# A change to a kernel

A Trainium2 kernel in raw Bass for eight cores. Each change is traced through the code before it is run; then its result is given, and at the end why.

## The inputs

From the reference program:

~~~python
kernel_name = 'mk_sandwich_d1_jaxref_2048_e48b06'
def setup_inputs(seed: int = 0):
    np.random.seed(seed)
    _w = jnp.asarray
    def _L0_attn_setup():
        import jax, jax.numpy as jnp
        import numpy as np
        DIM = 2048
        N_HEADS = 32
        N_KV_HEADS = 8
        HEAD_DIM = DIM // N_HEADS
        ROPE_BASE = 10000.0
        BATCH = 2
        SEQ = 2048
        def _rope_cos_sin(seq_len, dtype=jnp.float32):
            inv_freq = 1.0 / ROPE_BASE ** (jnp.arange(0, HEAD_DIM, 2, dtype=jnp.float32) / HEAD_DIM)
            pos = jnp.arange(seq_len, dtype=jnp.float32)
            freqs = pos[:, None] * inv_freq[None, :]
            return (jnp.cos(freqs).astype(dtype), jnp.sin(freqs).astype(dtype))
        def _apply_rope(x, cos, sin):
            cos = cos[None, None, :, :]
            sin = sin[None, None, :, :]
            x_even = x[..., ::2]
            x_odd = x[..., 1::2]
            rot_even = x_even * cos - x_odd * sin
            rot_odd = x_even * sin + x_odd * cos
            out = jnp.stack((rot_even, rot_odd), axis=-1)
            return out.reshape(x.shape)
        key = jax.random.key(seed)
        ks = jax.random.split(key, 5)
        s = 0.02
        return {'x': jax.random.normal(ks[0], (BATCH, SEQ, DIM), dtype=jnp.float32), 'wq': jax.random.normal(ks[1], (DIM, N_HEADS * HEAD_DIM), dtype=jnp.float32) * s, 'wk': jax.random.normal(ks[2], (DIM, N_KV_HEADS * HEAD_DIM), dtype=jnp.float32) * s, 'wv': jax.random.normal(ks[3], (DIM, N_KV_HEADS * HEAD_DIM), dtype=jnp.float32) * s, 'wo': jax.random.normal(ks[4], (DIM, DIM), dtype=jnp.float32) * s}
    _L0_attn_in = _L0_attn_setup()
    def _L0_ffn_setup():
        import jax, jax.numpy as jnp
        import numpy as np
        ZERO_POINT = 128.0
        def _dequant(wq, scale):
            return (wq.astype(jnp.float32) - ZERO_POINT) * scale[:, None]
        key = jax.random.key(seed)
        ks = jax.random.split(key, 7)
        H, I = (2048, 8192)
        B, S = (2, 2048)
        hidden_state = jax.random.normal(ks[0], (B, S, H), dtype=jnp.float32)
        gate_w = jax.random.randint(ks[1], (I, H), 0, 256, dtype=jnp.int32)
        up_w = jax.random.randint(ks[2], (I, H), 0, 256, dtype=jnp.int32)
        down_w = jax.random.randint(ks[3], (H, I), 0, 256, dtype=jnp.int32)
        gate_scale = jax.random.uniform(ks[4], (I,), dtype=jnp.float32) * 0.02
        up_scale = jax.random.uniform(ks[5], (I,), dtype=jnp.float32) * 0.02
        down_scale = jax.random.uniform(ks[6], (H,), dtype=jnp.float32) * 0.02
        return {'hidden_state': hidden_state, 'gate_w': gate_w, 'gate_scale': gate_scale, 'up_w': up_w, 'up_scale': up_scale, 'down_w': down_w, 'down_scale': down_scale}
    _L0_ffn_in = _L0_ffn_setup()
    _d = {
        "L0_attn_x": _L0_attn_in["x"],
        "L0_attn_wq": _L0_attn_in["wq"],
        "L0_attn_wk": _L0_attn_in["wk"],
        "L0_attn_wv": _L0_attn_in["wv"],
        "L0_attn_wo": _L0_attn_in["wo"],
        "L0_ffn_gate_w": _L0_ffn_in["gate_w"],
        "L0_ffn_gate_scale": _L0_ffn_in["gate_scale"],
        "L0_ffn_up_w": _L0_ffn_in["up_w"],
        "L0_ffn_up_scale": _L0_ffn_in["up_scale"],
        "L0_ffn_down_w": _L0_ffn_in["down_w"],
        "L0_ffn_down_scale": _L0_ffn_in["down_scale"],
    }
    _x0 = _d["L0_attn_x"]
    _d["L0_attn_x"] = jax.random.normal(jax.random.fold_in(jax.random.key(seed), 1), (4, 2048, 2048), dtype=_x0.dtype)
    del _x0
    return _d
~~~

## The kernel

This version passes the check below. Parts that the changes do not touch are left out, as marked.

~~~python
import ml_dtypes
import numpy as np
from collections import namedtuple
from contextlib import ExitStack
import concourse.bass as bass
import concourse.mybir as mybir
from concourse.bass_utils import run_bass_kernel_spmd
F32 = mybir.dt.float32
BF16 = mybir.dt.bfloat16
I32 = mybir.dt.int32
AX = mybir.AxisListType.X
OP = mybir.AluOpType
ACT = mybir.ActivationFunctionType
DIM = 2048
SEQ = 2048
HD = 64
EPS = 1e-5
KB = 1024
NX = 16
NP = 8
NG = 8
XS = 3
FS = 5
NK = 5
KR = 2
OSTART = 259
LAG = 3
PS = 5
QOFF = 13
NST = 32 * 9
QSTART = [0, 4, 9, 13, 18, 22, 27, 31]
BOUND = 8
DS = 8
NIB = 64
NGRP = 62
WB = 3
HS = 40
NSP = (NIB - HS) // 4
PRODUCTS = {1: ("u", "S1", "E1"), 2: ("t", "S2", "-B11"), 3: ("t", "A11", "B12-B22"),
            4: ("e", "A22", "B21-B11"), 5: ("e", "S5", "-B22"), 6: ("t", "S6", "E2"),
            7: ("u", "S7", "E3")}
ORDER = [3, 4, 1, 2, 5, 7, 6]
COPIES = [3, 4, 1, 2, 5]
ORDER0 = [4, 1, 7, 3, 5, 2, 6]
COPIES0 = [4, 1, 3, 5, 2]
AFTER = {2: 3, 5: 4, 7: 1, 6: 2}
def _bank_pieces():
    def piece(cc, ch, off):
        s = max((cc // 2) * 128 + 64 * (cc % 2), ch * 512)
        return (cc, s, (ch + 1) * 512 - s, off)
    lo = [[piece(0, 0, 0)],
          [piece(1, 0, 0), piece(7, 0, 448)],
          [piece(2, 0, 0), piece(6, 0, 384)],
          [piece(3, 0, 0), piece(5, 0, 320)],
          [piece(4, 0, 256)]]
    hi = [[piece(8, 1, 0)],
          [piece(9, 1, 0), piece(15, 1, 448)],
          [piece(10, 1, 0), piece(14, 1, 384)],
          [piece(11, 1, 0), piece(13, 1, 320)],
          [piece(12, 1, 256)]]
    full = [[piece(cc, 1, 0)] for cc in range(8)]
    return [(lo[0], lo[1]), (lo[2], lo[3]), (lo[4], full[0]),
            (full[1], hi[0]), (full[2], hi[1]), (full[3], hi[2]),
            (full[4], hi[3]), (hi[4], full[5]), (full[6], full[7])]
STEPS = _bank_pieces()
STEP_COLS = [(0, 1024), (0, 1024), (256, 1024), (0, 1024), (0, 1024), (0, 1024),
             (0, 1024), (256, 1024), (0, 1024)]
STEP_MASKS = [[(0, 512, 2), (960, 64, 1)], [(0, 512, 2), (384, 448, 2)], [(256, 64, 1)],
              [(512, 64, 1)], [(512, 448, 2)], [(512, 384, 2)], [(512, 320, 2)],
              [(256, 64, 1)], []]
MASKED_STEPS = sum(1 for m in STEP_MASKS if m)
def masks_through(i):
    h, s = divmod(i, 9)
    return h * MASKED_STEPS + sum(1 for m in STEP_MASKS[:s + 1] if m)
class Ctx:
    pass
class Chain:
    def __init__(self, e, sem):
        self.e, self.sem, self.n = e, sem, 0
    def inc(self, ins):
        ins.then_inc(self.sem, 1)
        self.n += 1
    def wait(self):
        self.e.wait_ge(self.sem, self.n)
SEMS = """eye_in ones_in const_in wo_inA wo_inB dsc_in gs_in out_st
eye_rdy ln_mv ln_nm ln_rstd ln_nmr ln_done own_cp xt_tr xt_ev k_mm v_mm k_rd k_rot v_ev kt_tr kt_ev
kn_rdy kn_t kn_diag kn_b q_mm q_rd q2_rdy c_rdy q_rot
s_mm exp_done mask_done pv_mm den_rdy att_done
o_mm o_ev o_mv o_rstd x2_add x2_mv x2_rstd l3_done
wz g_mm u_mm silu_done h_done wz_d
zp_rdy b_rdy w_z w_prep prod copied c_pool c_dve hr_in
d_mm y_mm y_ev y_mv y_rstd yr_done xr_done out_add
self_dve self_act self_pool""".split()
GROUPS = [("x_in", XS), ("wk_in", 4), ("wv_in", 4), ("wq_in", 2), ("q_in", 2), ("xo_in", 2), ("x2_st", 2), ("xt_in", 2), ("l3_in", 2),
          ("x2_in", NP), ("wc_in", 2), ("w_in", WB),
          ("hs_st", NSP), ("wd_in", DS)]
Sems = namedtuple("Sems", SEMS + [n for n, _ in GROUPS])
def build_nc():
    nc = bass.Bass("TRN2", target_bir_lowering=False)
    c = Ctx()
    c.nc = nc
    din = lambda name, shape, dt: nc.dram_tensor(name, list(shape), dt, kind="ExternalInput").ap()
    c.xb = din("xb", [SEQ, DIM], F32)
    c.xown = din("xown", [1024, DIM], F32)
    c.wq_p = din("wq_p", [NG, 128, 4096], F32)
    c.wk_p = din("wk_p", [4, 128, 2048], F32)
    c.wv_p = din("wv_p", [4, 128, 2048], F32)
    c.wo_p = din("wo_p", [4, 128, 8192], F32)
    c.wg_p = din("wg_p", [64, 128, 2048], I32)
    c.wu_p = din("wu_p", [64, 128, 2048], I32)
    c.wd_p = din("wd_p", [4, 16, 128, 2048], I32)
    c.gsc = din("gsc", [128, 64], F32)
    c.usc = din("usc", [128, 64], F32)
    c.dsc = din("dsc", [1, 2048], F32)
    c.qcos = din("qcos", [128, 256], F32)
    c.qsin = din("qsin", [128, 256], F32)
    c.kcos = din("kcos", [128, 512], F32)
    c.ksin = din("ksin", [128, 512], F32)
    c.mask = din("mask", [128, 64], BF16)
    c.eye = din("eye", [128, 128], F32)
    c.ones = din("ones", [1, 16384], BF16)
    c.out = nc.dram_tensor("out", [1024, DIM], F32, kind="ExternalOutput").ap()
    c.x2scr = nc.dram_tensor("x2scr", [1024, DIM], F32).ap()
    c.hscr = nc.dram_tensor("hscr", [NSP, 128, 4096], BF16).ap()
    with ExitStack() as top:
        one = lambda n: top.enter_context(nc.semaphore(n))
        c.s = Sems(*[one(n) for n in SEMS],
                   *[[one(f"{n}{k}") for k in range(m)] for n, m in GROUPS])
        sb = lambda name, shape, dt: top.enter_context(nc.sbuf_tensor(name, shape, dt))
        END = 206976
        slab = sb("slab", [128, END // 2], BF16)
        def vb(off, cols, parts=128):
            return slab[0:parts, off // 2:off // 2 + cols]
        def vf(off, cols, parts=128):
            return slab[0:parts, off // 2:off // 2 + 2 * cols].bitcast(F32)
# ... lines 136 to 139 left out
        c.xown_t = vb(88 * KB, 16384)
        c.xt = [vf((120 + 8 * i) * KB, 2048) for i in range(XS)]
        c.l1 = [vb((144 + 4 * i) * KB, 2048) for i in range(2)]
        c.attT = vb(120 * KB, 16384)
        c.wq = [vb((152 + 8 * i) * KB, 4096) for i in range(2)]
# ... lines 145 to 147 left out
        c.p = [vb((184 + 2 * i) * KB, 1024) for i in range(PS)]
        c.kcos_s = vf(188 * KB, 512)
        c.ksin_s = vf(190 * KB, 512)
        c.kt4 = [vf((194 + i) * KB, 256) for i in range(4)]
        c.rden = vf(194 * KB, 1024)
# ... lines 153 to 180 left out
        c.nmr = sb("nmr", [128, 2], F32)
        c.negm = sb("negm", [128, 2], F32)
        c.qt4 = sb("qt4", [128, 512], F32)
        c.gsc_s = c.qt4[:, 0:64]
        c.usc_s = c.qt4[:, 64:128]
        c.ystat = c.qt4[:, 128:320]
        c.zpv = c.qt4[:, 320:321]
        c.qcos_s = sb("qcos_s", [128, 256], F32)
        c.qsin_s = sb("qsin_s", [128, 256], F32)
        c.eye_f = sb("eye_f", [128, 128], F32)
        c.qsq = c.eye_f[:].bitcast(BF16)
        c.eye_b = sb("eye_b", [128, 128], BF16)
        c.mask_s = sb("mask_s", [128, 64], BF16)
        c.stat6 = sb("stat6", [128, 24], F32)
        c.mv = sb("mv", [128, 4], F32)
        c.lnt = sb("lnt", [128, 2], F32)
        c.rstd = sb("rstd", [128, 2], F32)
        c.epsv = sb("epsv", [128, 1], F32)
        c.knm = sb("knm", [128, 8], F32)
# ... lines 200 to 203 left out
        c.ps = [top.enter_context(nc.psum_tensor(n, [128, 1024], F32))
# ... lines 205 to 207 left out
        def _(e):
            sp_program(c, e)
        @c.block.gpsimd
        def _(e):
            pool_program(c, e)
        @c.block.tensor
        def _(e):
            pe_program(c, e)
        @c.block.scalar
        def _(e):
            act_program(c, e)
        @c.block.vector
        def _(e):
            dve_program(c, e)
    return nc
def bank(c, i, n=1, parts=128):
    return c.ps[i // 2][0:parts, (i % 2) * 512:(i % 2 + n) * 512]
def wait_xt(c, e, t):
    if t < NK:
        e.wait_ge(c.s.xt_ev, t + 1)
    else:
        e.wait_ge(c.s.xt_in[t % 2], 16 * ((t - NK) // 2 + 1))
def wait_l3(c, e, p):
    for k in range(2):
        e.wait_ge(c.s.l3_in[k], 16 * ((p - k) // 2 + 1))
def k_bank(t):
    return [2, 3, 7, 5, 2][t] if t < NK else 2 + t % 2
def q_bank(g, p):
    return [7, 7, 7, 0, 1, 3, 0, 1][p] if g == 0 else 6 + p % 2
def q_slot(g, p):
    return 36 * (g - 1) - QOFF + QSTART[p]
UNITS = [(0, 0), (1, 0), (0, 1), (1, 1)]
DBANK = [0, 1, 2, 3, 7, 4, 5, 6]
ICG = list(range(NSP, 16)) + list(range(NSP))
def hblock(c, ib):
    k = ib if ib < HS else ib - HS
    return c.hslot[:, k * 1024:(k + 1) * 1024]
def hdown(c, ib):
    return c.hback[:, ib * 1024:(ib + 1) * 1024] if ib < 4 * NSP else hblock(c, ib)
def order(n):
    return ORDER if n else ORDER0
def copies(n):
    return COPIES if n else COPIES0
def chain_bank(n, name):
    return 4 * (n % 2) + "etu".index(name)
RESULTS = [(1, 0, 2), (0, 1, 3), (0, 0, 4), (1, 1, 1)]
def last_pv(h, ch):
    return h * 9 + (2 if ch == 0 else 8)
def sp_program(c, e):
    s = c.s
    def xt(t):
        e.wait_ge(s.ln_done, t + 1)
        if t == NK:
            e.wait_ge(s.wq_in[0], 16)
        e.wait_ge(s.v_mm, t - FS + 1)
        if t >= NK + FS:
            e.wait_ge(s.own_cp, t - NK - FS + 1)
        e.dma_start_transpose(out=c.fm[t % FS].rearrange("p (d o) -> p d o", d=16),
                              in_=c.l1[t % 2]).then_inc(s.xt_in[t % 2], 16)
    for t in range(NX):
        if t == NK:
            e.wait_ge(s.wv_in[2], 16)
        if t >= XS:
            e.wait_ge(s.ln_done, t - XS + 1)
        e.dma_start(out=c.xt[t % XS], in_=c.xb[t * 128:(t + 1) * 128, :]).then_inc(s.x_in[t % XS], 16)
        if t == 0:
            e.dma_start(out=c.eye_f[:], in_=c.eye).then_inc(s.eye_in, 16)
        if t == XS:
            e.dma_start(out=c.kcos_s, in_=c.kcos).then_inc(s.const_in, 16)
            e.dma_start(out=c.ksin_s, in_=c.ksin).then_inc(s.const_in, 16)
        if t == NK:
            e.dma_start(out=c.kT[64:65, :], in_=c.ones).then_inc(s.ones_in, 16)
            e.dma_start(out=c.qcos_s[:], in_=c.qcos).then_inc(s.const_in, 16)
            e.dma_start(out=c.qsin_s[:], in_=c.qsin).then_inc(s.const_in, 16)
            e.dma_start(out=c.mask_s[:], in_=c.mask).then_inc(s.const_in, 16)
        if t - XS >= NK:
            xt(t - XS)
    for t in range(NX - XS, NX):
        xt(t)
    for g in range(NG):
        if g >= 2:
            e.wait_ge(s.s_mm, 36 * (g - 1))
        elif g == 0:
            e.wait_ge(s.own_cp, NX - NK)
            e.wait_ge(s.wq_in[1], 16)
        for hf in range(2):
            e.wait_ge(s.q_rot, g * 2 + hf + 1)
            e.dma_start_transpose(out=c.qT128[g % 2][:, hf * 2048:(hf + 1) * 2048].rearrange("p (a t) -> p a t", a=16),
                                  in_=c.qrot[g][:, hf].rearrange("p h t r -> p (h t r)")).then_inc(s.q_in[hf], 16)
    for hf in range(2):
        e.wait_ge(s.q_in[hf], 16 * NG)
    e.dma_start(out=c.xo[0], in_=c.xown[0:128, :]).then_inc(s.xo_in[0], 16)
    e.wait_ge(s.pv_mm, NST)
    e.dma_start(out=c.xo[1], in_=c.xown[128:256, :]).then_inc(s.xo_in[1], 16)
    for p in range(NP):
        e.wait_ge(s.x2_add, p + 1)
        e.dma_start(out=c.x2scr[p * 128:(p + 1) * 128, :], in_=c.ap[p % 2]).then_inc(s.x2_st[p % 2], 16)
        if p + 2 < NP:
            e.dma_start(out=c.xo[p % 2], in_=c.xown[(p + 2) * 128:(p + 3) * 128, :]).then_inc(s.xo_in[p % 2], 16)
        e.wait_ge(s.l3_done, p + 1)
        e.dma_start_transpose(out=c.ln3.rearrange("p (d o) -> p d o", d=16)[:, :, p * 128:(p + 1) * 128],
                              in_=c.l3[p % 2]).then_inc(s.l3_in[p % 2], 16)
    for k in range(NSP):
        e.wait_ge(s.h_done, 8 * (k + 1))
        e.dma_start(out=c.hscr[k], in_=c.hslot[:, k * 4096:(k + 1) * 4096]).then_inc(s.hs_st[k], 16)
    e.wait_ge(s.prod, 7 * NGRP)
    for k in range(NSP):
        e.wait_ge(s.hs_st[k], 16)
        e.dma_start(out=c.hback[:, k * 4096:(k + 1) * 4096], in_=c.hscr[k]).then_inc(s.hr_in, 16)
    e.wait_ge(s.h_done, 2 * NIB)
    e.dma_start(out=c.dsc_b, in_=c.dsc.partition_broadcast(128)).then_inc(s.dsc_in, 16)
    e.wait_ge(s.x2_st[0], 4 * 16)
    e.wait_ge(s.x2_st[1], 4 * 16)
# ... lines 321 to 324 left out
    for p in range(NP):
        for hf in range(2):
# ... lines 327 to 330 left out
            e.dma_start(out=c.out[p * 128:(p + 1) * 128, hf * 1024:(hf + 1) * 1024],
                        in_=c.x2r[p][:, hf * 1024:(hf + 1) * 1024]).then_inc(s.out_st, 16)
    e.wait_ge(s.out_st, 2 * NP * 16)
def pool_program(c, e):
    s = c.s
    for k in range(4):
        e.dma_start(out=c.wk[:, k * 2048:(k + 1) * 2048], in_=c.wk_p[k]).then_inc(s.wk_in[k], 16)
    e.wait_ge(s.x_in[(NK - 2) % XS], 16 * ((NK - 2) // XS + 1))
    for k in range(4):
        e.dma_start(out=c.wv[:, k * 2048:(k + 1) * 2048], in_=c.wv_p[k]).then_inc(s.wv_in[k], 16)
    def wq_load(g):
        if g >= 2:
            e.wait_ge(s.q_mm, (g - 1) * NP)
        e.dma_start(out=c.wq[g % 2], in_=c.wq_p[g]).then_inc(s.wq_in[g % 2], 16)
    def own(t):
        wait_xt(c, e, t)
        e.tensor_copy(out=c.xown_t.rearrange("p (d o) -> p d o", d=16)[:, :, t * 64:(t + 1) * 64],
                      in_=c.fm[t % FS].rearrange("p (d o) -> p d o", d=16)[:, :, 0:64]).then_inc(s.own_cp, 1)
    wq_load(0)
    for t in range(NK, NX):
        own(t)
    def wo_part(k):
        cols = slice((k % 2) * 4096, (k % 2 + 1) * 4096)
        e.dma_start(out=c.wo[k // 2][:, cols], in_=c.wo_p[k // 2, :, cols]).then_inc(s.wo_inA, 16)
    def wo_load():
        e.wait_ge(s.q_mm, NG * NP)
        e.wait_ge(s.q_in[1], 16 * NG)
        for k in range(2, 4):
            e.dma_start(out=c.wo[k], in_=c.wo_p[k]).then_inc(s.wo_inB, 16)
        e.dma_start(out=c.wc[0], in_=c.wg_p[0]).then_inc(s.wc_in[0], 16)
        e.dma_start(out=c.wc[1], in_=c.wu_p[0]).then_inc(s.wc_in[0], 16)
    def masks(i):
        st = i % 9
        if not STEP_MASKS[st]:
            return
        e.wait_ge(s.exp_done, i + 1)
        for first, dist, n in STEP_MASKS[st]:
            view = c.pview(i % PS, first, dist, n)
            ins = e.tensor_tensor(out=view, in0=view,
                                  in1=c.mask_s[:, None, :].broadcast_to((128, n, 64)), op=OP.mult)
        ins.then_inc(s.mask_done, 1)
    wq_load(1)
    e.wait_ge(s.const_in, 80)
    for i in range(NST):
        masks(i)
        for g in range(2, NG):
            if i == 36 * (g - 2) + 2:
                wq_load(g)
        for k in range(4):
            if i == 36 * (k + 2) + 13:
                wo_part(k)
        if i == 36 * (NG - 1) + 3:
            wo_load()
    def group_load(n):
        w = c.wg_p if n % 2 == 0 else c.wu_p
        for k in range(2):
            e.dma_start(out=c.wraw[n % WB][k], in_=w[2 + 2 * (n // 2) + k]).then_inc(s.w_in[n % WB], 16)
    e.wait_ge(s.s_mm, NST)
    e.dma_start(out=c.wc[2], in_=c.wg_p[1]).then_inc(s.wc_in[1], 16)
    e.dma_start(out=c.wc[3], in_=c.wu_p[1]).then_inc(s.wc_in[1], 16)
    group_load(0)
    e.wait_ge(s.q_rot, NG * 2)
    e.dma_start(out=c.gsc_s, in_=c.gsc).then_inc(s.gs_in, 16)
    e.dma_start(out=c.usc_s, in_=c.usc).then_inc(s.gs_in, 16)
    e.wait_ge(s.o_mm, 32)
    group_load(1)
    own = Chain(e, s.self_pool)
    def sums(n):
        cp, at = c.cp[n % 2], copies(n)
        e.wait_ge(s.copied, 5 * n + 1 + max(at.index(3), at.index(4)))
        own.inc(e.tensor_tensor(out=cp[3], in0=cp[3], in1=cp[4], op=OP.add))
        e.wait_ge(s.copied, 5 * n + 1 + at.index(2))
        own.wait()
        e.tensor_tensor(out=cp[2], in0=cp[3], in1=cp[2], op=OP.subtract).then_inc(s.c_pool, 1)
        e.wait_ge(s.copied, 5 * n + 1 + at.index(5))
        e.wait_ge(s.c_pool, 2 * n + 1)
        e.tensor_tensor(out=cp[3], in0=cp[3], in1=cp[5], op=OP.subtract).then_inc(s.c_pool, 1)
    def down_load(gi):
        e.dma_start(out=c.wd[gi % DS], in_=c.wd_p[gi // 16, ICG[gi % 16]]).then_inc(s.wd_in[gi % DS], 16)
# ... lines 410 to 428 left out
def pe_program(c, e):
    s = c.s
    def xt_tr(t):
        e.wait_ge(s.ln_done, t + 1)
        if t >= 1:
            e.wait_ge(s.xt_ev, t)
        for dm in range(16):
            ins = e.transpose(bank(c, 0, 2).bitcast(BF16)[:, dm * 128:(dm + 1) * 128],
                              c.l1[t % 2][:, dm * 128:(dm + 1) * 128], c.eye_b[:])
        ins.then_inc(s.xt_tr, 1)
    def k_mm(t):
        wait_xt(c, e, t)
        if t >= NK - 1:
            e.wait_ge(s.k_rd, (1, 2, 5)[t - NK + 1] if t < NK + 2 else t - 1)
        for dm in range(16):
            if t == 0 and dm % 4 == 0:
                e.wait_ge(s.wk_in[dm // 4], 16)
            ins = e.matmul(bank(c, k_bank(t)), c.fm[t % FS][:, dm * 128:(dm + 1) * 128],
                           c.wk[:, dm * 512:(dm + 1) * 512], start=(dm == 0), stop=(dm == 15))
        ins.then_inc(s.k_mm, 1)
    def v_mm(t):
        if t == 1:
            e.wait_ge(s.k_rd, 4)
        if t >= 2:
            e.wait_ge(s.v_ev, t - 1)
        for dm in range(16):
            if t == 0 and dm % 4 == 0:
                e.wait_ge(s.wv_in[dm // 4], 16)
            ins = e.matmul(bank(c, 4 + t % 2), c.fm[t % FS][:, dm * 128:(dm + 1) * 128],
                           c.wv[:, dm * 512:(dm + 1) * 512], start=(dm == 0), stop=(dm == 15))
        ins.then_inc(s.v_mm, 1)
    def kt_tr(t):
        e.wait_ge(s.k_rot, t + 1)
        if t >= 1:
            e.wait_ge(s.kt_ev, t)
        for h in range(8):
            ins = e.transpose(bank(c, 6, parts=64).bitcast(BF16)[:, h * 128:(h + 1) * 128],
                              c.krot[t % KR][:, h * 64:(h + 1) * 64], c.eye_b[:])
        ins.then_inc(s.kt_tr, 1)
    e.wait_ge(s.eye_rdy, 1)
    xt_tr(0)
    for t in range(NK):
        if t + 1 < NK:
            xt_tr(t + 1)
        k_mm(t)
        if t >= 3:
# ... lines 475 to 521 left out
    def scores(i):
# ... lines 523 to 528 left out
        if i < 2:
            e.wait_ge(s.ones_in, 16)
            e.wait_ge(s.kt_ev, NX)
            e.wait_ge(s.q_rd, NP)
# ... lines 533 to 562 left out
    def o_bank(p, j):
        return (p * 4 + j + 6) % 8
    def o_mm(p, j, dm):
        return e.matmul(bank(c, o_bank(p, j)), c.attT[:, dm * 1024 + p * 128:dm * 1024 + (p + 1) * 128],
                        c.wo[j][:, dm * 512:(dm + 1) * 512], start=(dm == 0), stop=(dm == 15),
                        skip_group_check=True)
    for i in range(-QOFF, NST + LAG):
# ... lines 570 to 574 left out
        if k == 0:
            e.wait_ge(s.q_rd, NG * NP)
            e.wait_ge(s.wo_inA, 64)
            e.wait_ge(s.att_done, 2 * 27 + 1)
        if 0 <= k < 28:
            o_mm(0, k // 14, k % 14)
        for g in range(1, NG):
            for p in range(NP):
                k = i - q_slot(g, p)
                if 0 <= k < 4:
                    q_mms(g, p, 4 * k, 4 * k + 4)
    e.wait_ge(s.wo_inB, 32)
    e.wait_ge(s.exp_done, NST)
    e.wait_ge(s.att_done, 60)
# ... lines 589 to 601 left out
    def gate_mm(ib, hf):
        e.wait_ge(s.wz, 2 * ib + 1)
        for dm in range(16):
            ins = e.matmul(bank(c, hf * 4 + ib % 2), c.wc[2 * ib][:, dm * 128:(dm + 1) * 128],
                           c.ln3[:, dm * 1024 + hf * 512:dm * 1024 + (hf + 1) * 512],
                           start=(dm == 0), stop=(dm == 15))
        ins.then_inc(s.g_mm, 1)
    def up_mm(ib, hf):
        e.wait_ge(s.wz, 2 * ib + 2)
        for dm in range(16):
            ins = e.matmul(bank(c, hf * 4 + 2 + ib % 2), c.wc[2 * ib + 1][:, dm * 128:(dm + 1) * 128],
                           c.ln3[:, dm * 1024 + hf * 512:dm * 1024 + (hf + 1) * 512],
                           start=(dm == 0), stop=(dm == 15))
        ins.then_inc(s.u_mm, 1)
# ... lines 616 to 626 left out
    def weight(n, name):
        a, b = c.wraw[n % WB]
        return {"A11": a[:, 0:1024], "S7": a[:, 1024:2048], "S6": b[:, 0:1024], "A22": b[:, 1024:2048],
                "S1": c.wsum[n % WB][0], "S2": c.wsum[n % WB][1], "S5": c.wsum[n % WB][2]}[name]
    def tokens(name, k):
        if name in ("E1", "E2", "E3"):
            return c.esum[int(name[1]) - 1][:, k * 512:(k + 1) * 512]
        row, col = {"-B11": (0, 0), "B12-B22": (0, 1), "B21-B11": (1, 0), "-B22": (1, 1)}[name]
        return c.ln3[:, (8 * row + k) * 1024 + col * 512:(8 * row + k) * 1024 + (col + 1) * 512]
# ... lines 636 to 655 left out
    def d_mm(hq, tt, i, ic):
        ib = 4 * ICG[i] + ic
        return e.matmul(bank(c, DBANK[tt]), hdown(c, ib)[:, tt * 128:(tt + 1) * 128],
                        c.wd[(hq * 16 + i) % DS][:, ic * 512:(ic + 1) * 512],
                        start=(i == 0 and ic == 0), stop=(i == 15 and ic == 3), skip_group_check=True)
    for hq in range(4):
        e.wait_ge(s.wz_d, hq * 16 + 1)
        for tt in range(8):
            if hq == 0 and tt == 0:
                e.wait_ge(s.copied, 5 * (NGRP - 2) + 5)
                e.wait_ge(s.c_dve, 2 * (NGRP - 2) + 2)
            elif hq == 0 and tt == 5:
                e.wait_ge(s.copied, 5 * NGRP)
                e.wait_ge(s.c_dve, 2 * NGRP)
            elif hq > 0:
                e.wait_ge(s.y_ev, (hq - 1) * 8 + tt + 1)
            for ic in range(4):
# ... lines 673 to 689 left out
                ins.then_inc(s.y_mm, 1)
        else:
            for tt in range(8):
                for i in range(8, 16):
                    if tt == 0:
                        e.wait_ge(s.wz_d, hq * 16 + i + 1)
                    for ic in range(4):
                        ins = d_mm(hq, tt, i, ic)
                ins.then_inc(s.y_mm, 1)
def _preload_set(c, e, funcs):
    from concourse.hw_specs import get_activation_tables
    for idx, fns in enumerate(get_activation_tables(c.nc.m.arch).values()):
        if all(f in fns for f in funcs):
            return e.add_instruction(mybir.InstLoadActFuncSet(
                name=c.nc.get_next_instruction_name(),
                act_func_set_id=idx, ins=[], outs=[]))
    raise ValueError(f"no activation set contains {funcs}")
def act_program(c, e):
    s = c.s
    own = Chain(e, s.self_act)
    def inv_sqrt(k):
        own.inc(e.activation(out=c.lnt[:, k:k + 1], in_=c.mv[:, 2 * k + 1:2 * k + 2], func=ACT.Ln,
                             bias=c.epsv[:, 0:1], scale=1.0))
        own.wait()
        return e.activation(out=c.rstd[:, k:k + 1], in_=c.lnt[:, k:k + 1], func=ACT.Exp,
                            bias=0.0, scale=-0.5)
    _preload_set(c, e, [ACT.Exp, ACT.Ln])
    def rstd(t):
        e.wait_ge(s.ln_mv, t + 1)
        inv_sqrt(t % 2).then_inc(s.ln_rstd, 1)
    def norm(t):
        k = t % 2
        rstd(t)
        e.wait_ge(s.ln_rstd, t + 1)
        e.wait_ge(s.ln_nm, t - NK + 1)
        e.activation(out=c.nmr[:, k:k + 1], in_=c.negm[:, k:k + 1], func=ACT.Identity, bias=0.0,
                     scale=c.rstd[:, k:k + 1]).then_inc(s.ln_nmr, 1)
        e.wait_ge(s.ln_nmr, t - NK + 1)
        if t < NK + 2:
            e.wait_ge(s.xt_tr, t - 1)
        else:
            wait_xt(c, e, t - 2)
        e.activation(out=c.l1[k], in_=c.xt[t % XS], func=ACT.Identity, bias=c.nmr[:, k:k + 1],
                     scale=c.rstd[:, k:k + 1]).then_inc(s.ln_done, 1)
    def xt_ev(t):
        e.wait_ge(s.xt_tr, t + 1)
        src = bank(c, 0, 2).bitcast(BF16)
        e.copy(out=c.fm[t % FS][:], in_=src)
        e.copy(out=c.xown_t.rearrange("p (d o) -> p d o", d=16)[:, :, t * 64:(t + 1) * 64],
               in_=src.rearrange("p (d o) -> p d o", d=16)[:, :, 0:64]).then_inc(s.xt_ev, 1)
    def v_ev(t):
        e.wait_ge(s.v_mm, t + 1)
        dst = c.v[:, t * 768:(t + 1) * 768].rearrange("p (j r) -> p j r", j=4)
        src = bank(c, 4 + t % 2).rearrange("p (j r) -> p j r", j=4)
        e.copy(out=dst[:, :, 0:64], in_=src[:, :, 0:64])
        e.copy(out=dst[:, :, 128:192], in_=src[:, :, 64:128]).then_inc(s.v_ev, 1)
    def kt_ev(t):
        e.wait_ge(s.kt_tr, t + 1)
        e.copy(out=c.kT.rearrange("p (h k) -> p h k", h=8)[0:64, :, t * 128:(t + 1) * 128],
               in_=bank(c, 6, parts=64).bitcast(BF16).rearrange("p (h k) -> p h k", h=8)).then_inc(s.kt_ev, 1)
    e.wait_ge(s.eye_rdy, 1)
    for t in range(NK):
        rstd(t)
        xt_ev(t)
    kt_ev(0)
    kt_ev(1)
    v_ev(0)
    kt_ev(2)
    norm(NK)
    v_ev(1)
    kt_ev(3)
    v_ev(2)
    kt_ev(4)
    norm(NK + 1)
    v_ev(3)
    v_ev(4)
    for t in range(NK, NX):
        if t + 2 < NX:
            norm(t + 2)
        if t > NK:
            kt_ev(t - 1)
        v_ev(t)
    kt_ev(NX - 1)
    def bound(g, hf):
        e.wait_ge(s.q2_rdy, g * 2 + hf + 1)
        own.inc(e.activation(out=c.cg[:], in_=c.cg[:], func=ACT.Ln, bias=c.epsv[:, 0:1], scale=1.0))
        own.wait()
        e.activation(out=c.cg[:], in_=c.cg[:], func=ACT.Exp, bias=0.0, scale=0.5).then_inc(s.c_rdy, 1)
    def exps(i):
        c0, c1 = STEP_COLS[i % 9]
        e.wait_ge(s.s_mm, i + 1)
        if i >= PS:
            e.wait_ge(s.pv_mm, i - PS + 1)
        e.activation(out=c.p[i % PS][:, c0:c1], in_=bank(c, 2 * (i % 2), 2)[:, c0:c1], func=ACT.Exp,
                     bias=0.0, scale=1.0).then_inc(s.exp_done, 1)
    def inv_den(h, ch):
        odd = (h // 4) % 2
        nr, dr = odd * 64, (1 - odd) * 64
        den = bank(c, 4 + ch)[dr:dr + 64, :]
        e.wait_ge(s.pv_mm, last_pv(h, ch) + 1)
        own.inc(e.activation(out=den, in_=den, func=ACT.Ln, bias=0.0, scale=1.0))
        own.wait()
        if h >= 1:
            e.wait_ge(s.att_done, 2 * (h - 1) + ch + 1)
        e.activation(out=c.rden[nr:nr + 64, ch * 512:(ch + 1) * 512], in_=den, func=ACT.Exp,
                     bias=0.0, scale=-1.0).then_inc(s.den_rdy, 1)
# ... lines 796 to 818 left out
    def zero(n):
        e.wait_ge(s.w_in[n % WB], 32 * (n // WB + 1))
        for w in c.wraw[n % WB]:
            e.activation(out=w, in_=w, func=ACT.Identity, bias=c.zpv, scale=1.0).then_inc(s.w_z, 1)
    def copy(n, k):
        m = copies(n)[k]
        e.wait_ge(s.prod, 7 * n + 1 + order(n).index(m))
        if n >= 2 and k == 0:
            e.wait_ge(s.silu_done if n % 2 == 0 else s.h_done, 4 * (n // 2) + 4)
        e.copy(out=c.cp[n % 2][m], in_=bank(c, chain_bank(n, PRODUCTS[m][0]))).then_inc(s.copied, 1)
    def silu(q, k):
        n = 2 * (q - 1)
        blk, hf, m = RESULTS[k]
        e.wait_ge(s.c_pool if k < 2 else s.c_dve, 2 * n + 1 + k % 2)
        e.wait_ge(s.h_done, 4 * (q - 1) + k + 1)
        ib = 2 * q + blk
        e.activation(out=c.gs[k], in_=c.cp[0][m], func=ACT.Silu, bias=0.0,
                     scale=c.gsc_s[:, ib:ib + 1]).then_inc(s.silu_done, 1)
    e.wait_ge(s.gs_in, 32)
    e.wait_ge(s.zp_rdy, 1)
    for u, (ib, hf) in enumerate(UNITS):
# ... lines 840 to 859 left out
        if n + 2 < NGRP:
            zero(n + 2)
    _preload_set(c, e, [ACT.Exp, ACT.Ln])
    for tt in range(NP):
        k = tt % 2
        e.wait_ge(s.y_mv, tt + 1)
        inv_sqrt(k).then_inc(s.y_rstd, 1)
        e.wait_ge(s.y_rstd, tt + 1)
        own.inc(e.activation(out=c.nmr[:, k:k + 1], in_=c.negm[:, k:k + 1], func=ACT.Identity,
                             bias=0.0, scale=c.rstd[:, k:k + 1]))
        e.wait_ge(s.x2_in[tt], 16)
        own.wait()
        for hf in range(2):
            if tt == NP - 1 and hf == 1:
                e.wait_ge(s.yr_done, 1)
            half = c.x2r[tt][:, hf * 1024:(hf + 1) * 1024]
            e.activation(out=half, in_=half, func=ACT.Identity, bias=c.nmr[:, k:k + 1],
                         scale=1.0).then_inc(s.xr_done, 1)
def dve_program(c, e):
    s = c.s
    own = Chain(e, s.self_dve)
    e.memset(c.epsv[:], EPS)
    e.memset(c.knm[:], 0.0)
    e.memset(c.v.rearrange("p (a r) -> p a r", r=192)[:, :, 64:128], 1.0)
    e.wait_ge(s.eye_in, 16)
    e.tensor_copy(out=c.eye_b[:], in_=c.eye_f[:]).then_inc(s.eye_rdy, 1)
    def stats(t):
        e.wait_ge(s.x_in[t % XS], 16 * (t // XS + 1))
        if t >= 1:
            e.wait_ge(s.ln_mv, t)
        for q in range(4):
            ins = e.bn_stats(out=c.stat6[:, q * 6:(q + 1) * 6], in_=c.xt[t % XS][:, q * 512:(q + 1) * 512])
        own.inc(ins)
        own.wait()
        if t >= NK + 2:
            e.wait_ge(s.ln_rstd, t - 1)
        e.bn_aggr(out=c.mv[:, 2 * (t % 2):2 * (t % 2) + 2], in_=c.stat6[:]).then_inc(s.ln_mv, 1)
        if t >= NK:
            e.wait_ge(s.ln_mv, t + 1)
            if t >= NK + 2:
                e.wait_ge(s.ln_nmr, t - 1 - NK)
            e.tensor_scalar(out=c.negm[:, t % 2:t % 2 + 1], in0=c.mv[:, 2 * (t % 2):2 * (t % 2) + 1],
                            scalar1=-1.0, scalar2=None, op0=OP.mult).then_inc(s.ln_nm, 1)
    def norm(t):
        k = t % 2
        e.wait_ge(s.ln_rstd, t + 1)
        if t >= 2:
            e.wait_ge(s.xt_tr, t - 1)
        e.tensor_scalar(out=c.l1[k][:], in0=c.xt[t % XS][:], scalar1=c.mv[:, 2 * k:2 * k + 1],
                        scalar2=c.rstd[:, k:k + 1], op0=OP.subtract, op1=OP.mult).then_inc(s.ln_done, 1)
    def rope(src, nh, cos, sin, tmp, dst, rd):
        sv = src.rearrange("p (h j two) -> p h j two", h=nh, two=2)
        cb = cos[:, None, :].broadcast_to((128, nh, 32))
        sb = sin[:, None, :].broadcast_to((128, nh, 32))
        own.wait()
        e.tensor_tensor(out=tmp[0], in0=sv[:, :, :, 0], in1=cb, op=OP.mult)
        e.tensor_tensor(out=tmp[1], in0=sv[:, :, :, 1], in1=sb, op=OP.mult)
        e.tensor_tensor(out=tmp[2], in0=sv[:, :, :, 0], in1=sb, op=OP.mult)
        e.tensor_tensor(out=tmp[3], in0=sv[:, :, :, 1], in1=cb, op=OP.mult).then_inc(rd[0], 1)
        e.wait_ge(rd[0], rd[1])
        e.tensor_tensor(out=dst[:, :, 0:32], in0=tmp[0], in1=tmp[1], op=OP.subtract)
        return e.tensor_tensor(out=dst[:, :, 32:64], in0=tmp[2], in1=tmp[3], op=OP.add)
    def k_rope(t):
        e.wait_ge(s.k_mm, t + 1)
        if t == 0:
            e.wait_ge(s.const_in, 32)
        if t >= KR:
            e.wait_ge(s.kt_tr, t - KR + 1)
        dst = c.krot[t % KR].rearrange("p (h r) -> p h r", h=8)
        rope(bank(c, k_bank(t)), 8, c.kcos_s[:, t * 32:(t + 1) * 32], c.ksin_s[:, t * 32:(t + 1) * 32],
             [x.rearrange("p (h j) -> p h j", h=8) for x in c.kt4], dst, (s.k_rd, t + 1)).then_inc(s.k_rot, 1)
        e.wait_ge(s.k_rot, t + 1)
        own.inc(e.tensor_tensor(out=c.ksq[:], in0=c.krot[t % KR][:], in1=c.krot[t % KR][:], op=OP.mult))
        own.wait()
        own.inc(e.reduce_sum(out=c.kn8[:], in_=c.ksq.rearrange("p (h r) -> p h r", h=8), axis=AX))
        own.wait()
        ins = e.tensor_tensor(out=c.knm[:], in0=c.knm[:], in1=c.kn8[:], op=OP.max)
        if t < NX - 1:
            own.inc(ins)
        else:
            ins.then_inc(s.kn_rdy, 1)
    def q_rope(g, p):
        e.wait_ge(s.q_mm, g * NP + p + 1)
        if g == 0 and p % 4 == 0:
            wait_xt(c, e, NX - 2 + p // 4)
        elif g == NG - 1 and p == 0:
            e.wait_ge(s.q_mm, (NG - 1) * NP)
        elif 1 <= g < NG - 1 and p % 4 == 0:
            e.wait_ge(s.q_in[p // 4], 16 * g)
        dst = c.qrot[g][:, p // 4, :, p % 4, 0:64]
        own.inc(rope(bank(c, q_bank(g, p))[:, 0:256], 4, c.qcos_s[:, p * 32:(p + 1) * 32],
                     c.qsin_s[:, p * 32:(p + 1) * 32],
                     [c.qt4[:, 128 * k:128 * (k + 1)].rearrange("p (h j) -> p h j", h=4) for k in range(4)],
                     dst, (s.q_rd, g * NP + p + 1)))
        own.wait()
        sq = (c.ksq[:, 0:256] if g == 0 and p < 4 else c.qsq).rearrange("p (h r) -> p h r", h=4)
        own.inc(e.tensor_tensor(out=sq, in0=dst, in1=dst, op=OP.mult))
        own.wait()
        own.inc(e.reduce_sum(out=c.q2[:, (p % 4) * 4:(p % 4) * 4 + 4], in_=sq, axis=AX))
    def q_norm(g, hf):
        own.wait()
        if g * 2 + hf >= 1:
            e.wait_ge(s.q_rot, g * 2 + hf)
        e.tensor_scalar(out=c.cg[:], in0=c.q2[:], scalar1=c.kmaxb[:, g:g + 1], scalar2=None,
                        op0=OP.mult).then_inc(s.q2_rdy, 1)
    def q_bound(g, hf):
        e.wait_ge(s.c_rdy, g * 2 + hf + 1)
        dst = c.qrot[g][:, hf].rearrange("p h t r -> p t h r")[:, :, :, 64]
        e.tensor_scalar(out=dst, in0=c.cg.rearrange("p (t h) -> p t h", t=4), scalar1=-1.0, scalar2=None, op0=OP.mult).then_inc(s.q_rot, 1)
    for t in range(NK):
        stats(t)
        norm(t)
    for t in range(NK - 2):
        k_rope(t)
    stats(NK)
    k_rope(NK - 2)
    for t in range(NK, NX):
        if t + 1 < NX:
            stats(t + 1)
        if t == NK:
            k_rope(NK - 1)
        elif t >= NK + 2:
            k_rope(t - 2)
    q_rope(0, 0)
    k_rope(NX - 2)
    q_rope(0, 1)
    k_rope(NX - 1)
    q_rope(0, 2)
    e.wait_ge(s.own_cp, NX - 1 - NK)
    e.memset(c.ones8[:], 1.0)
    e.wait_ge(s.kn_t, 1)
    own.inc(e.reduce_max(out=c.kc[:], in_=bank(c, 7, parts=8)[:, 0:128], axis=AX))
    own.wait()
    e.tensor_scalar(out=c.kdiag[:], in0=c.eye_f[0:8, 0:8], scalar1=c.kc[:, 0:1], scalar2=None,
                    op0=OP.mult).then_inc(s.kn_diag, 1)
    q_rope(0, 3)
    e.wait_ge(s.kn_b, 1)
    own.inc(e.tensor_copy(out=c.kmaxb[:], in_=bank(c, 7)[:, 0:8]))
    q_norm(0, 0)
    q_rope(0, 4)
    q_bound(0, 0)
    for p in range(5, NP):
        q_rope(0, p)
    q_norm(0, 1)
    q_bound(0, 1)
    def att(h, ch):
        nr = ((h // 4) % 2) * 64
# ... lines 1007 to 1019 left out
        e.tensor_tensor(out=c.attT[r0:r0 + 64, (h // 2) * 1024 + ch * 512:(h // 2) * 1024 + (ch + 1) * 512],
                        in0=bank(c, 4 + ch)[nr:nr + 64, :], in1=c.rden[nr:nr + 64, ch * 512:(ch + 1) * 512],
                        op=OP.mult).then_inc(s.att_done, 1)
    for i in range(-QOFF, NST + LAG + 1):
        for ch in range(2):
# ... lines 1025 to 1036 left out
    def aggr(k):
        own.wait()
        return e.bn_aggr(out=c.mv[:, 2 * k:2 * k + 2], in_=c.stat6[:])
    def zero_point(w):
        return e.tensor_scalar(out=w[:], in0=w[:], scalar1=-128.0, scalar2=None, op0=OP.add)
    def wz(ib):
        e.wait_ge(s.wc_in[ib], 32)
        zero_point(c.wc[2 * ib]).then_inc(s.wz, 1)
        zero_point(c.wc[2 * ib + 1]).then_inc(s.wz, 1)
    for p in range(NP):
# ... lines 1047 to 1052 left out
        e.wait_ge(s.o_rstd, p + 1)
        own.inc(e.tensor_scalar(out=a[:], in0=a[:], scalar1=c.mv[:, 0:1], scalar2=c.rstd[:, 0:1],
                                op0=OP.subtract, op1=OP.mult))
        e.wait_ge(s.xo_in[p % 2], 16 * (p // 2 + 1))
        own.wait()
# ... lines 1058 to 1064 left out
        if p >= 2:
            e.wait_ge(s.l3_in[p % 2], 16 * (p // 2))
        e.tensor_scalar(out=c.l3[p % 2][:], in0=a[:], scalar1=c.mv[:, 2:3], scalar2=c.rstd[:, 1:2],
                        op0=OP.subtract, op1=OP.mult).then_inc(s.l3_done, 1)
        if 5 <= p < 7:
            wz(p - 5)
    def wzd(gi):
        e.wait_ge(s.wd_in[gi % DS], 16 * (gi // DS + 1))
        zero_point(c.wd[gi % DS]).then_inc(s.wz_d, 1)
    def quarter(row, col):
        return c.ln3.rearrange("p (d o) -> p d o", d=16)[:, 8 * row:8 * row + 8, col * 512:(col + 1) * 512]
    def token_sum(k, x, y):
        e.tensor_tensor(out=c.esum[k].rearrange("p (d o) -> p d o", d=8), in0=quarter(*x), in1=quarter(*y),
                        op=OP.add).then_inc(s.b_rdy, 1)
    def prep(n):
        a, b = c.wraw[n % WB]
        a11, a12, a21, a22 = a[:, 0:1024], a[:, 1024:2048], b[:, 0:1024], b[:, 1024:2048]
        s1, s2, s5 = c.wsum[n % WB]
        e.wait_ge(s.w_z, 2 * n + 2)
        e.tensor_tensor(out=s1, in0=a11, in1=a22, op=OP.add)
        e.tensor_tensor(out=s2, in0=a21, in1=a22, op=OP.add)
        own.inc(e.tensor_tensor(out=s5, in0=a11, in1=a12, op=OP.add))
        own.wait()
        e.tensor_tensor(out=a12, in0=a12, in1=a22, op=OP.subtract)
        e.tensor_tensor(out=a21, in0=a21, in1=a11, op=OP.subtract).then_inc(s.w_prep, 1)
    def results(n):
        cp, at = c.cp[n % 2], copies(n)
# ... lines 1092 to 1097 left out
        if n % 2:
            q = 1 + n // 2
            for k, (blk, hf, m) in enumerate(RESULTS):
# ... lines 1101 to 1105 left out
                e.scalar_tensor_tensor(out=hblock(c, ib)[:, hf * 512:(hf + 1) * 512], in0=cp[m],
                                       scalar=c.usc_s[:, ib:ib + 1], in1=c.gs[k],
                                       op0=OP.mult, op1=OP.mult).then_inc(s.h_done, 1)
    def hidden(u):
        ib, hf = UNITS[u]
        e.wait_ge(s.silu_done, u + 1)
        e.wait_ge(s.u_mm, u + 1)
        e.scalar_tensor_tensor(out=hblock(c, ib)[:, hf * 512:(hf + 1) * 512],
                               in0=bank(c, hf * 4 + 2 + ib % 2), scalar=c.usc_s[:, ib:ib + 1],
                               in1=c.gs[u], op0=OP.mult, op1=OP.mult).then_inc(s.h_done, 1)
    e.wait_ge(s.q_rot, NG * 2)
    e.memset(c.zpv, -128.0).then_inc(s.zp_rdy, 1)
    e.wait_ge(s.gs_in, 32)
    hidden(0)
    e.wait_ge(s.x2_st[0], 64)
# ... lines 1121 to 1130 left out
    e.wait_ge(s.b_rdy, 3)
    e.tensor_tensor(out=quarter(1, 0), in0=quarter(1, 0), in1=quarter(0, 0), op=OP.subtract).then_inc(s.b_rdy, 1)
    e.wait_ge(s.b_rdy, 4)
    e.tensor_scalar(out=quarter(0, 0), in0=quarter(0, 0), scalar1=-1.0, scalar2=None, op0=OP.mult).then_inc(s.b_rdy, 1)
    hidden(3)
    e.wait_ge(s.u_mm, 4)
    e.tensor_tensor(out=quarter(0, 1), in0=quarter(0, 1), in1=quarter(1, 1), op=OP.subtract).then_inc(s.b_rdy, 1)
    e.wait_ge(s.b_rdy, 6)
    e.tensor_scalar(out=quarter(1, 1), in0=quarter(1, 1), scalar1=-1.0, scalar2=None, op0=OP.mult).then_inc(s.b_rdy, 1)
    def wzd(gi):
        e.wait_ge(s.wd_in[gi % DS], 16 * (gi // DS + 1))
        zero_point(c.wd[gi % DS]).then_inc(s.wz_d, 1)
# ... lines 1143 to 1152 left out
    def y_ev(hq, tt):
        e.wait_ge(s.y_mm, hq * 8 + tt + 1)
        e.tensor_tensor(out=c.y[tt][:, hq * 512:(hq + 1) * 512], in0=bank(c, DBANK[tt]),
                        in1=c.dsc_b[:, hq * 512:(hq + 1) * 512], op=OP.mult).then_inc(s.y_ev, 1)
    def y_stats(hq, tt):
        return e.bn_stats(out=c.ystat[:, tt * 24 + hq * 6:tt * 24 + hq * 6 + 6],
                          in_=c.y[tt][:, hq * 512:(hq + 1) * 512])
    def y_half(tt, hf):
        half = c.x2r[tt][:, hf * 1024:(hf + 1) * 1024]
        return e.scalar_tensor_tensor(out=half, in0=c.y[tt][:, hf * 1024:(hf + 1) * 1024],
                                      scalar=c.rstd[:, tt % 2:tt % 2 + 1], in1=half,
                                      op0=OP.mult, op1=OP.add)
    def y_out(tt):
        for hf in range(2):
            e.wait_ge(s.xr_done, 2 * tt + hf + 1)
            y_half(tt, hf).then_inc(s.out_add, 1)
    ahead = 6
    e.wait_ge(s.dsc_in, 16)
    for hq in range(3):
        for gi in range(ahead, min(64, hq * 16 + 20)):
# ... lines 1173 to 1181 left out
    for tt in range(NP):
# ... lines 1183 to 1186 left out
        own.wait()
        own.inc(e.bn_aggr(out=c.mv[:, 2 * k:2 * k + 2], in_=c.ystat[:, tt * 24:(tt + 1) * 24]))
        own.wait()
        e.tensor_scalar(out=c.negm[:, k:k + 1], in0=c.mv[:, 2 * k:2 * k + 1], scalar1=-1.0, scalar2=None,
                        op0=OP.mult).then_inc(s.y_mv, 1)
        if 1 <= tt < NP - 1:
            y_out(tt - 1)
# ... lines 1194 to 1200 left out
def make_in_maps(x, wq, wk, wv, wo, gw, gscale, uw, uscale, dw, dscale):
# ... lines 1202 to 1225 left out
    pos = np.arange(SEQ, dtype=np.float32)
    fr = pos[:, None] * inv[None, :]
    cosf = np.cos(fr).astype(np.float32)
    sinf = np.sin(fr).astype(np.float32)
    rr = np.arange(128)
    in_maps = []
    for core in range(8):
        b, delta = core // 2, core % 2
        m = dict(common)
        perm = np.where(rr < 64, rr + 64, rr - 64) if delta else rr.copy()
        gperm = (np.arange(16)[:, None] * 128 + perm[None, :]).ravel()
        m["xb"] = np.ascontiguousarray(x[b][gperm])
        ownrows = (np.arange(16)[:, None] * 128 + delta * 64 + np.arange(64)[None, :]).ravel()
        m["xown"] = np.ascontiguousarray(x[b][ownrows])
        pp = np.arange(8)[None, :]
        posq = (2 * pp + (rr[:, None] >= 64)) * 128 + delta * 64 + (rr[:, None] % 64)
        m["qcos"] = np.ascontiguousarray((cosf[posq] / 8.0).astype(np.float32).reshape(128, 256))
        m["qsin"] = np.ascontiguousarray((sinf[posq] / 8.0).astype(np.float32).reshape(128, 256))
        post = np.arange(16)[None, :] * 128 + perm[:, None]
        m["kcos"] = np.ascontiguousarray(cosf[post].astype(np.float32).reshape(128, 512))
        m["ksin"] = np.ascontiguousarray(sinf[post].astype(np.float32).reshape(128, 512))
        qrel = delta * 64 + np.arange(64)
        mask = (perm[:, None] <= qrel[None, :]).astype(np.float32)
        m["mask"] = mask.astype(ml_dtypes.bfloat16)
        in_maps.append(m)
    return in_maps
def kernel(L0_attn_x, L0_attn_wq, L0_attn_wk, L0_attn_wv, L0_attn_wo,
# ... lines 1253 to 1269 left out
    for core in range(8):
        b, delta = core // 2, core % 2
        ownrows = (np.arange(16)[:, None] * 128 + delta * 64 + np.arange(64)[None, :]).ravel()
        out[b][ownrows] = res.results[core]["out"]
    return out
~~~

## The check

Each version is built for the chip and then run in the instruction-level simulator with its race detector on. The run must end, and the outputs must be finite and agree with the reference within bounds. A version can fail by a data race, a semaphore race, a deadlock, NaN or inf, wrong values, a read of memory that it has not written, or a refusal by the build. The simulator fills memory that was never written with NaN and refuses most reads of bytes that still belong to an earlier tile. The race detector takes semaphore waits and drains, with what follows from them, as order. Queue order serves between TensorE's matmuls and transposes, except in the row-tile case below; on another engine it does not order a compute instruction's write after an earlier compute instruction's read, whatever the distance. It also counts as data races, when nothing orders them, two engines on one PSUM bank and 32-partition quadrant, reads included; two matmuls from different row tiles of one tiling mode into one bank and quadrant; and two Pool instructions in which different Q7 cores both read or both write the same 16 partitions, the cores being counted from each operand's start partition. A wait on an engine's compute instruction covers its earlier compute instructions. Most reads of SBUF or PSUM bytes last written under another tensor's name are refused, padding included.

## Change 1, to the kernel above

~~~diff
--- before.py
+++ after.py
@@ -721,11 +721,13 @@
         k = t % 2
         rstd(t)
         e.wait_ge(s.ln_rstd, t + 1)
-        e.wait_ge(s.ln_nm, t - NK + 1)
+        e.wait_ge(s.ln_nm, t + 1)
         e.activation(out=c.nmr[:, k:k + 1], in_=c.negm[:, k:k + 1], func=ACT.Identity, bias=0.0,
                      scale=c.rstd[:, k:k + 1]).then_inc(s.ln_nmr, 1)
-        e.wait_ge(s.ln_nmr, t - NK + 1)
-        if t < NK + 2:
+        e.wait_ge(s.ln_nmr, t + 1)
+        if t < 2:
+            pass
+        elif t < NK + 2:
             e.wait_ge(s.xt_tr, t - 1)
         else:
             wait_xt(c, e, t - 2)
@@ -748,8 +750,10 @@
         e.copy(out=c.kT.rearrange("p (h k) -> p h k", h=8)[0:64, :, t * 128:(t + 1) * 128],
                in_=bank(c, 6, parts=64).bitcast(BF16).rearrange("p (h k) -> p h k", h=8)).then_inc(s.kt_ev, 1)
     e.wait_ge(s.eye_rdy, 1)
+    norm(0)
     for t in range(NK):
-        rstd(t)
+        if t + 1 < NK:
+            norm(t + 1)
         xt_ev(t)
     kt_ev(0)
     kt_ev(1)
@@ -891,22 +895,14 @@
             ins = e.bn_stats(out=c.stat6[:, q * 6:(q + 1) * 6], in_=c.xt[t % XS][:, q * 512:(q + 1) * 512])
         own.inc(ins)
         own.wait()
-        if t >= NK + 2:
+        if t >= 2:
             e.wait_ge(s.ln_rstd, t - 1)
         e.bn_aggr(out=c.mv[:, 2 * (t % 2):2 * (t % 2) + 2], in_=c.stat6[:]).then_inc(s.ln_mv, 1)
-        if t >= NK:
-            e.wait_ge(s.ln_mv, t + 1)
-            if t >= NK + 2:
-                e.wait_ge(s.ln_nmr, t - 1 - NK)
-            e.tensor_scalar(out=c.negm[:, t % 2:t % 2 + 1], in0=c.mv[:, 2 * (t % 2):2 * (t % 2) + 1],
-                            scalar1=-1.0, scalar2=None, op0=OP.mult).then_inc(s.ln_nm, 1)
-    def norm(t):
-        k = t % 2
-        e.wait_ge(s.ln_rstd, t + 1)
+        e.wait_ge(s.ln_mv, t + 1)
         if t >= 2:
-            e.wait_ge(s.xt_tr, t - 1)
-        e.tensor_scalar(out=c.l1[k][:], in0=c.xt[t % XS][:], scalar1=c.mv[:, 2 * k:2 * k + 1],
-                        scalar2=c.rstd[:, k:k + 1], op0=OP.subtract, op1=OP.mult).then_inc(s.ln_done, 1)
+            e.wait_ge(s.ln_nmr, t - 1)
+        e.tensor_scalar(out=c.negm[:, t % 2:t % 2 + 1], in0=c.mv[:, 2 * (t % 2):2 * (t % 2) + 1],
+                        scalar1=-1.0, scalar2=None, op0=OP.mult).then_inc(s.ln_nm, 1)
     def rope(src, nh, cos, sin, tmp, dst, rd):
         sv = src.rearrange("p (h j two) -> p h j two", h=nh, two=2)
         cb = cos[:, None, :].broadcast_to((128, nh, 32))
@@ -966,10 +962,11 @@
         e.wait_ge(s.c_rdy, g * 2 + hf + 1)
         dst = c.qrot[g][:, hf].rearrange("p h t r -> p t h r")[:, :, :, 64]
         e.tensor_scalar(out=dst, in0=c.cg.rearrange("p (t h) -> p t h", t=4), scalar1=-1.0, scalar2=None, op0=OP.mult).then_inc(s.q_rot, 1)
-    for t in range(NK):
+    for t in range(NK - 1):
         stats(t)
-        norm(t)
-    for t in range(NK - 2):
+    k_rope(0)
+    stats(NK - 1)
+    for t in range(1, NK - 2):
         k_rope(t)
     stats(NK)
     k_rope(NK - 2)
~~~

### Trace

1. Hunks, in order.
 - ACT `norm`: `ln_nm` and `ln_nmr` thresholds go from `t - NK + 1` to `t + 1`; the `xt_tr` wait is skipped for t < 2. Touches `negm`, `nmr`, `rstd`, `l1`.
 - ACT start: `norm(0)`, then in the loop `norm(t + 1)` before `xt_ev(t)`; the bare `rstd(t)` goes.
 - DVE `stats`: the `ln_rstd` wait now holds from t = 2. The `negm` product with its `ln_nm` increment runs for all t, with `ln_nmr >= t - 1` from t = 2. DVE `norm` is deleted, with its waits on `ln_rstd` and `xt_tr` and its `ln_done` increment.
 - DVE order: `stats(0..3)`, `k_rope(0)`, `stats(4)`, `k_rope(1)`, `k_rope(2)`, `stats(5)`, `k_rope(3)`.

2. Semaphore counts. `ln_nm` gets one increment per `stats(t)`, t = 0..15, so after `stats(t)` it stands at t+1, which is what `norm(t)` asks. `ln_nmr` and `ln_done` get one each per ACT `norm(t)`. ACT calls `norm(0)`, then 1..4 in the loop, then `norm(NK)`, `norm(NK + 1)`, and `norm(t + 2)` for t = 5..13, that is 7..15. Each of 16 tiles appears once. `ln_done` reaches 16 as before, now from one engine only, so no two engines can meet one threshold out of turn.

3. Does ACT deadlock at the start? ACT order is norm0, norm1, xt_ev0, norm2, xt_ev1, norm3, xt_ev2, norm4, xt_ev3, xt_ev4. PE order is xt_tr0, xt_tr1, k_mm0, xt_tr2, k_mm1, xt_tr3, k_mm2, xt_tr4, k_mm3.
 - norm0 needs `ln_mv` 1 and `ln_nm` 1 from `stats(0)`. xt_tr0 needs `ln_done` 1.
 - norm2 waits `xt_tr >= 1`: only xt_tr0. norm3 waits `xt_tr >= 2`: xt_tr1 needs `ln_done` 2 and `xt_ev` 1, both issued earlier on ACT. norm4 waits `xt_tr >= 3`: xt_tr2 needs `ln_done` 3, `xt_ev` 2, and k_mm0 in front, which needs `xt_ev` 1 and `wk_in`.
 - norm4 is followed by xt_ev3, whose xt_tr3 needs `ln_done` 4 and `xt_ev` 3, both already past.
 No cycle on this side.

4. Does DVE's early `k_rope(0)` close a cycle? It stands before `stats(4)`, hence before norm4. It waits `k_mm >= 1` and `const_in >= 32`. k_mm0 needs xt_tr1, which needs norm1 and xt_ev0, which need only `stats(0)` and `stats(1)`. The tables are issued by SP at t = 3, after `ln_done >= 1`. `stats(3)` needs x tile 3, issued at `ln_done >= 1`, and `ln_rstd`, `ln_nmr` at 2, from norm1. `stats(4)` needs tile 4 (`ln_done >= 2`) and `ln_rstd`, `ln_nmr` at 3, from norm2, whose needs are met by `stats(2)`. So `stats(4)` is reached without norm4.

5. `k_rope(1)` needs k_mm1, behind xt_tr2 (`ln_done` 3, `xt_ev` 2). `k_rope(2)` needs k_mm2 and `kt_tr >= 1`. The place of `kt_tr(0)` in PE's `if t >= 3` body is left out, but that body follows k_mm3, which needs xt_tr4 and norm4. Norm4 needs `stats(4)`, now in front of `k_rope(1)` on DVE. `kt_tr(0)` itself needs `k_rot` 1, from the now earlier `k_rope(0)`. `stats(5)` keeps its place after `k_rope(2)`, and ACT's `norm(NK)` keeps its place after `kt_ev(2)`. The move only makes results available sooner.

6. `mv` and `negm` reuse. For t = 2, `bn_aggr` writes `mv[:, 0:2]`. The ACT reader of the variance is Ln of tile 0; `ln_rstd >= 1` from the following Exp covers it. The DVE reader of the mean is the `negm` product of tile 0; `own.wait()` on the later `bn_stats(2)` covers it. `negm[:, 0:1]` is rewritten after `ln_nmr >= 1`, so ACT has read it. For t = 5 the values are 4 and 4; for t = 15, 14 and 14. The same-engine read of fresh `mv` is behind `e.wait_ge(s.ln_mv, t + 1)`; the Trainium skill's VectorE page states that the pipeline drain alone would not make it safe. `stat6` is rewritten after `ln_mv >= t`.

7. ACT scratch reuse. Is `rstd[k]` overwritten by Exp(t) while the `l1` activation of t-2 still reads it? In `inv_sqrt`, `own.wait()` waits on Ln(t), issued after that activation, and a wait on an engine's compute instruction covers its earlier compute instructions. The write of `nmr[k]` comes after the same wait and `ln_rstd >= t + 1`. Ln(t) writes `lnt[k]`, last read by Exp(t-2), already waited on through `ln_rstd >= t - 1` inside norm(t-2). The normalising activation reads `nmr` after `ln_nmr >= t + 1` and `rstd` after `ln_rstd >= t + 1`. All closed.

8. `l1[t % 2]` reuse. Tiles 0 and 1 are first writes. Tile 2 writes `l1[0]` after `xt_tr >= 1`; tile 4 after `xt_tr >= 3`, whose third transpose set read `l1[0]`; tile 6 after 5. Tile 7 onward takes the unchanged `wait_xt` branch.

9. `xt` slots. SP refills slot t % 3 after `ln_done >= t - 2`. The ACT activation of t-3 has then read it, and that activation was behind `ln_mv`, after DVE's `bn_stats`. ACT itself sees the DMA's data through DVE's `x_in` wait followed by `ln_mv`. For t = 4: slot 1, `ln_done >= 2`, tile 1 normalised.

10. Do lost DVE waits leave something open? The deleted `xt_tr` wait protected only `l1`, no longer written by DVE; the deleted `ln_rstd` wait protected `rstd` reads and `mv`, covered in step 6. `k_rope(1)` now follows `stats(4)`: `rope` begins with `own.wait()`, whose count includes `bn_stats(4)`, later than every reader of `kt4`, `ksq`, `kn8` in `k_rope(0)`. The initial `knm` memset is covered by the earlier `own.wait()` calls.

11. PSUM around the early `k_rope(0)`: it reads bank 2. k_mm1, k_mm2, k_mm3 write banks 3, 7, 5; transposes use 0, 1 and 6. k_mm4 returns to bank 2 behind `k_rd >= 1`. The tables: `kcos_s` and `ksin_s` at 188 and 190 KiB are waited on by `const_in >= 32`. Could `qcos` increments make up that count? SP issues them at t = 5 after `ln_done >= 3` and `wv_in[2]`; DVE's wait had no order against them before either, since the old wait followed `ln_done` 5, and moving it earlier adds no increment source. The wait sits no closer to those loads than it did, so the exposure does not grow. `krot` and `ksq` addresses are left out.

12. `epsv` for norm0: ACT waits `eye_rdy` before it, and DVE's memset precedes that increment. Legality: Identity with `[128,1]` bias and scale, fp32 in and bf16 out in SBUF, was the form for t >= 5. Values: `rstd*x - mean*rstd` equals `(x - mean)*rstd` up to fp32 rounding.

13. Weighing. No cycle, uncovered reuse or count error turned up. The riskiest new access is ACT's write of `l1[t % 2]` for t = 2..4 against PE's transposes, closed by `e.wait_ge(s.xt_tr, t - 1)`. Next is the early `k_rope(0)`, whose inputs do not depend on norm4. The forecast is a pass, with slight doubt for the unseen PE lines and addresses.

Verdict before the run: it passes the check (chance of passing: 90 in 100).

### Result

The version failed with a semaphore race.

~~~text
SemaphoreRace: SP (I-60) increments semaphore 102:const_in from 32 to 48 and is not ordered after DVE (I-15793)'s wait for it >= 32, which can be met by SP (I-52) (incremented it to 16), SP (I-53) (incremented it to 32) and also by SP (I-53) (incremented it to 32) and this update: on hardware the wait may pass after either.
~~~

## Trying a fix

The message sets DVE's `e.wait_ge(s.const_in, 32)` in `k_rope(0)` against SP's third increment, 32 to 48. I-52 and I-53 are the `kcos` and `ksin` loads; counting SP's instructions, I-60 is `qcos`. That load is issued at t = 5 behind `wv_in[2]` and `ln_done >= 3`; neither follows `k_rope(0)` nor the completion of both table loads. So shares of `qcos` can fill the count while a share of a table is missing. The hoisted `k_rope(0)` set it off: `stats(4)`, which waits for tile 4, issued behind the tables, used to precede it. Step 11 dismissed this by counting increment sources. `qcos` can be made to follow the wait or the increments counted. An SP wait for 32 supplies the second, covers `qsin` and `mask` too, and keeps the early `k_rope(0)`.

~~~diff
--- before.py
+++ after.py
@@ -278,4 +278,5 @@
         if t == NK:
             e.dma_start(out=c.kT[64:65, :], in_=c.ones).then_inc(s.ones_in, 16)
+            e.wait_ge(s.const_in, 32)
             e.dma_start(out=c.qcos_s[:], in_=c.qcos).then_inc(s.const_in, 16)
             e.dma_start(out=c.qsin_s[:], in_=c.qsin).then_inc(s.const_in, 16)
~~~

Only `kcos` and `ksin` can bring the semaphore to 32 before SP passes its new wait, so all three later increments follow the ones that DVE counts. SP waits only on its own two earlier loads, which closes no cycle, and the total of 80 for Pool is unchanged. What remains is a second fault behind the first, in the left-out addresses of `krot` and `ksq` or in the order around the early `k_rope(0)`; the printed waits give no sign of one. Chance of passing: 88 in 100.

The patched version passed the check.

The run confirms that holding `qcos`, `qsin` and `mask` behind both table loads removes the race; the patched version was not run on a chip. It is a cure: a real SP wait, with the early `k_rope(0)` kept. It gives up the overlap of those loads, and of SP's later work, with unfinished table loads. An untested alternative is to wait for `x_in[1] >= 32` before `k_rope(0)`.

## Why change 1 failed

An increment that a wait does not count is safe when it is ordered after the wait or after the increments counted. Before the change neither held, but likely tile 4's completion had made both table increments certain: the DMA page of the Trainium skill makes each engine's semaphore increment land after its earlier writes. It also reports stale data when two DMAs in flight share a semaphore; no chip run shows it here.

The trace in hindsight. Step 11 asked the right question, whether `qcos` could make up the count, and closed it falsely. Its ground, "DVE's wait had no order against them before either", looked only for an order of the later increments after the wait. It missed the likely protection, that the two wanted increments were already certain when the wait was reached. "The exposure does not grow" was therefore unproved and wrong.

The printed code supports this: in SP's loop, tile 4's `dma_start` follows `ksin` on the same queue, `stats(4)` waits for that tile, and the diff moves `k_rope(0)` ahead of `stats(NK - 1)`. `stats(3)` covers only tile 3, issued before the tables.

Step 4 tested that move for a cycle only and did not list what the `x_in` wait of `stats(4)` had guaranteed. Step 5's "The move only makes results available sooner" is false: `stats(4)` now stands behind the waits of `k_rope(0)`. Step 13 carried the error into its forecast of a pass; that the inputs of `k_rope(0)` do not depend on norm4 is true, but it says nothing of which DMAs make up the count. Step 2 holds: the counts of `ln_nm`, `ln_nmr` and `ln_done` recount correctly.

To carry over. When a change moves a wait on a semaphore shared by several DMAs ahead of another DMA wait, check whether that other wait was what made the wanted increments certain. If nothing else has made the wanted increments certain when the moved wait is reached, later DMAs can add to the same semaphore before it passes, and nothing orders them after the wanted increments, a threshold below the full total no longer identifies which data landed.
